# A change to a kernel

A Trainium2 kernel in raw Bass. Each change is traced through the code before it is run; then its result is given, and at the end why.

## The inputs

The reference program's inputs, by name, type and shape:

~~~text
x: float32 [3125, 64]
src: int32 [100000]
dst: int32 [100000]
edge_attr_128: float32 [100000, 128]
edge_attr_64: float32 [100000, 64]
edge_type_32: int32 [100000]
L0_gnn_relation_weight: float32 [32, 64, 64]
L0_gnn_res_w1: float32 [64, 64]
L0_gnn_res_w2: float32 [64, 64]
L2_gnn_W_f: float32 [256, 64]
L2_gnn_b_f: float32 [64]
L2_gnn_W_s: float32 [256, 64]
L2_gnn_b_s: float32 [64]
L3_gnn_W1l: float32 [64, 320]
L3_gnn_b1l: float32 [320]
L3_gnn_W1r: float32 [64, 320]
L3_gnn_b1r: float32 [320]
L3_gnn_att1: float32 [5, 64]
L3_gnn_bias1: float32 [64]
L3_gnn_W2l: float32 [64, 320]
L3_gnn_b2l: float32 [320]
L3_gnn_W2r: float32 [64, 320]
L3_gnn_b2r: float32 [320]
L3_gnn_att2: float32 [5, 64]
L3_gnn_bias2: float32 [64]
L3_gnn_Wfc: float32 [64, 64]
L3_gnn_bfc: float32 [64]
~~~

## The kernel

This version passes the check below. Parts that the changes do not touch are left out, as marked.

~~~python
from contextlib import ExitStack, contextmanager
import concourse.bass as bass
from concourse import mybir
P = 128
N, D = 3125, 64
E = 100000
R = 32
H = 5
HD = H * D
DE = 128
NB = N // 125
NR = P * NB
J = 784
EP = P * J
# ... lines 15 to 17 left out
K = 28
NCH = J // K
CE = 128
CH = EP // CE
# ... lines 22 to 26 left out
S = NT * TS
SP = 95
SQ = S // SP
assert S >= CH + N // WD + 1 and SP * SQ == S and NB % WD == 0
EG = 4
CW = P * EG
NC = EP // CW
WN = NB
NWIN = N // WN
WC = WN * H
LP, LQ = 108, 3
LS = LP * LQ
U = 6
FP = 16
assert LS >= NC + NWIN + 1 and LS % (2 * U) == 0 and NC % 2 == 0
WR = 42
ZC = D + 2
ZH = H * ZC
TR = ZH + D
KC = 12
# ... lines 47 to 50 left out
CR, CQ = 112, J // 112
PN, BP = 4, 8
# ... lines 53 to 61 left out
class Chain:
    def __init__(self, eng, sem):
        self.eng, self.sem, self.n, self.turn = eng, sem, 0, None
    def count(self):
        return self.n if self.turn is None else self.turn + self.n
    def mark(self, ins):
        self.n += 1
        ins.then_inc(self.sem, 1)
        return self.count()
    def wait(self, at=None):
        self.eng.wait_ge(self.sem, self.count() if at is None else at)
    def link(self, ins):
        self.mark(ins)
        self.wait()
    def begin(self, i, each):
        self.before, self.each, self.turn = self.n, each, i * each
    def end(self, turns):
        assert self.n - self.before == self.each, (self.n - self.before, self.each)
        self.n = self.before + self.each * turns
        self.turn = None
class Space:
# ... lines 83 to 85 left out
    def sb(self, name, shape, dt=f32):
        return self.ctx.enter_context(self.nc.sbuf_tensor(self.own(name), shape, dt))
    def ps(self, name, shape, dt=f32):
        return self.ctx.enter_context(self.nc.psum_tensor(self.own(name), shape, dt))
    def sem(self, name):
        self.sems.append(self.ctx.enter_context(self.nc.semaphore(self.own(name))))
        return self.sems[-1]
# ... lines 93 to 110 left out
def setup(nc, g, a):
# ... lines 112 to 120 left out
    g.idxEnd, g.idxCar = g.sb("idxEnd", [P, NB], i32), g.sb("idxCar", [P, NB], i32)
    g.idxStart, g.row0 = g.sb("idxStart", [P, NB], i32), g.sb("row0", [P, 1], i32)
    with phase(nc) as s:
# ... lines 124 to 131 left out
        cleared = s.sem("cleared")
# ... lines 133 to 206 left out
def first_tables(nc, g, a):
# ... lines 208 to 211 left out
    PT = NP // CR
    with phase(nc) as t:
# ... lines 214 to 224 left out
        last, last_i = t.sb("last", [CR, CQ]), t.sb("last_i", [CR, CQ], i32)
# ... lines 226 to 234 left out
        first_i, first = t.sb("first_i", [CH // 7, 7], i32), t.sb("first", [CH // 7, 7])
        ones, iotaI = t.sb("ones", [P, P]), t.sb("iotaI", [P, P], i32)
        diag = t.sb("diag", [CH // 7, 7, CH // 7])
        win, begin = t.sb("win", [P, CH]), t.sb("begin", [P, CH])
# ... lines 239 to 241 left out
        before = t.sb("before", [P, max(SQ, PT) + 1, CH], bf16)
# ... lines 243 to 252 left out
        with nc.Block() as block:
# ... lines 254 to 310 left out
            def _(pe):
                for b in range(NB):
# ... lines 313 to 317 left out
                    for h in range(2):
                        if b >= 1:
                            pe.wait_ge(half_out[h], b)
                        for q in range(2):
                            end = pe.matmul(psH[:, h, q * 512:(q + 1) * 512], xT[:, b % 2, :],
                                            w[:, (2 * h + q) * 512:(2 * h + q + 1) * 512], start=True, stop=True)
                        end.then_inc(half_made[h], 1)
                    if b == 1:
                        pe.wait_ge(wide, 1)
                        for q in range(7):
                            at = (q % 4) * (CH // 7)
                            end = pe.matmul(psX[:, q // 4, at:at + CH // 7], ones[0:CH // 7, :], diag[:, q, :],
# ... lines 330 to 333 left out
                for q in range(CQ):
                    end = pe.transpose(psX[:, q // 4, (q % 4) * CR:(q % 4 + 1) * CR], hps[:, q, :], g.ident[0:CR, 0:CR])
# ... lines 336 to 463 left out
class Tiles:
    GS = 4
    NG = (TS + GS - 1) // GS
# ... lines 467 to 470 left out
        self.hot = s.sb("hot", [P, 2, 2 * TS, P], bf16)
        self.tile = s.sb("tile", [P, 2, NB, TC], bf16)
        self.ps, self.iota = s.ps("psA", [P, self.RING, 512]), s.ps("ps_iota", [P, P])
# ... lines 474 to 478 left out
        at = bass.ds(tile * TS, TS) if not isinstance(tile, int) else slice(tile * TS, (tile + 1) * TS)
# ... lines 480 to 514 left out
        at = bass.ds(before * P, P) if not isinstance(before, int) else slice(before * P, (before + 1) * P)
# ... lines 516 to 519 left out
def relation_rows(nc, g, a):
    M = NP // BP // NCH
    PC, W = M * BP, BP * CE
# ... lines 523 to 525 left out
    with phase(nc) as s:
        stage, rows = s.sb("stage_i", [P, 2, K], i32), s.sb("rows_s", [P, 2, K, 2 * D])
        locs, near = s.sb("pair_loc", [P, 2, PC * CE], bf16), s.sb("near", [P, 2, W], bf16)
        hot, window = s.sb("pair_hot", [P, 2, W]), s.sb("window", [P, 2, BP, D])
# ... lines 530 to 533 left out
        two = lambda name: [s.sem(f"{name}{k}") for k in range(2)]
        locs_in, window_in, run_out, t_out, x_out = (two(n) for n in ("locs_in", "window_in", "run_out", "t_out", "x_out"))
        dve_c, copied, staged, numbered, laned, told = (
            s.sem(n) for n in ("dve_c", "copied", "staged", "numbered", "laned", "told"))
# ... lines 538 to 541 left out
        with nc.Block() as block:
# ... lines 543 to 552 left out
                def turn(i, first, last):
                    for k in range(2):
                        x = i * 2 + k
                        base = nc.values_load_multi_w_load_instructions(
                            g.pair_base[0:1, bass.ds(x * M, M)], engines=[mybir.EngineType.SP], min_val=0, max_val=NR // PN - BP,
                            skip_runtime_bounds_check_because="bounded where the table is made")[1]
                        for m in range(M):
                            n = k * M + m
                            sp.wait_ge(paired, batch(i, n) + 1)
                            sp.dma_start(window[:, n % 2], blocks[:, bass.ds(base[m], BP), 0:D]).then_inc(window_in[n % 2], 16)
                            if m == 2:
                                if not (last and k == 1):
                                    sp.wait_ge(hot_ready, x * M + 1)
                                    load_locs(x + 1, 1 - k)
                                if not (first and k == 0):
                                    tiles.store(sp, i * TB + (2 * k - 1), 1)
                            if m == 4 and not (first and k == 0):
                                store_runs(x - 1, 1 - k)
                            if m == 6:
                                tiles.store(sp, i * TB + 2 * k, 0)
# ... lines 573 to 595 left out
            def _(pe):
                tiles.pe_begin(pe)
                pe.sem_inc(paired, 2)
                with pe.Fori(0, NCH // 2) as i:
                    for n in range(2 * M):
# ... lines 601 to 612 left out
                        for at in (2 * m, 2 * m + 1):
                            r, part = 2 * k + at // Tiles.NG, at % Tiles.NG
# ... lines 615 to 618 left out
            def _(act):
# ... lines 620 to 632 left out
                def turn(i, last):
                    for n in range(2 * M):
                        k, m = divmod(n, M)
                        if n + 1 < 2 * M:
                            pair_hots(i, n + 1)
                        elif not last:
                            pair_hots(i + 1, 0)
                        for at in (2 * m, 2 * m + 1):
                            r, part = 2 * k + at // Tiles.NG, at % Tiles.NG
                            tiles.move(act, i * TB + r, r, part, i * (TB // 2) + r // 2)
                        if m == M - 1:
                            x = i * 2 + k
                            act.wait_ge(got[k], i * (16 * K) + 16 * K)
                            act.dma_start(g.t_rows.rearrange("p (j c) -> p j c", c=D)[:, bass.ds(x * K, K), :],
                                          rows[:, k, :, 0:D]).then_inc(t_out[k], 16)
                            act.dma_start(g.x_src.rearrange("(j p) c -> p j c", p=P)[:, bass.ds(x * K, K), :],
                                          rows[:, k, :, D:2 * D]).then_inc(x_out[k], 16)
# ... lines 650 to 659 left out
            def _(v):
# ... lines 661 to 680 left out
                before = c.n
# ... lines 682 to 694 left out
def relation_scores(nc, g):
    B, HK = 4, K // 2
    TURNS = NCH // B
    with phase(nc) as s:
# ... lines 699 to 708 left out
        hot, counted = ([s.sem(f"{n}{k}") for k in range(2)] for n in ("hot", "counted"))
        made, dve, degrees, total, before, sq, sqd = (
# ... lines 711 to 722 left out
        with nc.Block() as block:
# ... lines 724 to 752 left out
                def turn(i, last):
                    for k in range(B):
                        x = i * B + k
                        act.wait_ge(summed, x + (B + 1))
                        act.activation(ef[:, k], ef[:, k], ACT.Tanh).then_inc(tanh, 1)
                        if not last:
                            load_dst(act, mybir.EngineType.Activation, x + B, k, HK)
# ... lines 760 to 765 left out
            def _(v):
# ... lines 767 to 785 left out
                def add(i, k):
                    v.wait_ge(ef_in[k], i * 16 + 16)
                    v.wait_ge(z_in[k], i * (16 * K) + 16 * K)
                    v.tensor_tensor(ef[:, k], ef[:, k], dst_z[:, k], ALU.add).then_inc(summed, 1)
# ... lines 790 to 798 left out
                def turn(i, last):
                    for k in range(B):
                        if k + 1 < B:
                            add(i, k + 1)
                        elif not last:
                            add(i + 1, 0)
                        count(i, k)
                        reduce(i, k)
# ... lines 807 to 816 left out
                for h in range(2):
                    v.wait_ge(turned, h + 1)
                    lo, hi = (0, 4) if h == 0 else (4, CQ)
                    end = v.tensor_copy(rows[:, lo:hi, :], psS[0:CR, h, 0:(hi - lo) * CE].rearrange("r (q e) -> r q e", e=CE))
                end.then_inc(moved, 1)
                deg, cum, tot, start, has = (w[:, n, :] for n in range(5))
                t1, q, cross, end, t2 = (w[:, n, :] for n in range(5, 10))
# ... lines 824 to 858 left out
            def _(pe):
# ... lines 860 to 873 left out
                for q in range(CQ):
                    end = pe.transpose(psS[0:CR, q // 4, (q % 4) * CE:(q % 4 + 1) * CE], sj[:, q * CR:(q + 1) * CR], g.ident[:, :])
# ... lines 876 to 880 left out
def carry_over(nc, g, s, heads, first, last, out, combine):
# ... lines 882 to 885 left out
    ps = s.ps("ps_carry", [P, 2, P])
    pt = s.ps("ps_carried", [P, 2, D])
    ready, turned, scanned, back, chain = (s.sem(f"carry_{n}") for n in ("ready", "turned", "scanned", "back", "chain"))
# ... lines 889 to 973 left out
def scan_columns(v, out, data, prev, cont, first, last):
    for f in range(first, last):
        end = v.tensor_tensor_scan(out[:, :, f], cont, data[:, :, f], prev[:, f:f + 1], ALU.mult, ALU.add)
# ... lines 977 to 983 left out
        self.scanned, self.ready = s.sem("scanned"), s.sem("ready")
# ... lines 985 to 1006 left out
    def turn(self, act, i, k):
        act.wait_ge(self.scanned, i * 2 + k + 3)
        act.wait_ge(self.free[k], i + 1)
        act.activation(self.run[:, k], self.sums[:, k].rearrange("p c j -> p j c"), ACT.Copy).then_inc(self.ready, 1)
# ... lines 1011 to 1022 left out
def weighted_sums(nc, g):
    with phase(nc) as s:
# ... lines 1025 to 1028 left out
        dve_c, weighted, relaid, firsts = s.sem("dve_c"), s.sem("weighted"), s.sem("relaid"), s.sem("firsts")
        zero, zeroed, zeros = s.sb("zero_rows", [P, (EP + NR) * D // P // 16]), s.sem("zeroed"), s.sem("zeros_stored")
        with nc.Block() as block:
# ... lines 1032 to 1040 left out
            def _(v):
                c = Chain(v, dve_c)
                sums.dve_begin(c, v)
                def weigh(i, k):
                    c.link(v.tensor_copy(ws[:, k, :], g.score[:, 0, bass.ds((i * 2 + k) * K, K)]))
                    v.wait_ge(got[k], i * 16 + 16)
                    v.tensor_tensor(rows[:, k], rows[:, k], ws[:, k, :].unsqueeze(2).to_broadcast([P, K, D]),
                                    ALU.mult).then_inc(weighted, 1)
# ... lines 1049 to 1062 left out
                def turn(i, last):
                    weigh(i, 1)
                    scan(i, 0)
                    if not last:
                        weigh(i + 1, 0)
                    scan(i, 1)
                weigh(0, 0)
                before = c.n
# ... lines 1071 to 1095 left out
                def turn(i, last):
                    relay(i, 1)
                    sums.turn(act, i, 0)
                    if not last:
                        relay(i + 1, 0)
                    sums.turn(act, i, 1)
# ... lines 1102 to 1113 left out
        self.part, self.carried = s.sb("part", [P, NB, D]), s.sb("carried", [P, 2, D])
# ... lines 1115 to 1127 left out
    def add(self, v):
        v.wait_ge(self.got_e, 16 * NB)
        v.wait_ge(self.got_c, 16 * NB)
        v.tensor_tensor(self.out[:, :, :], self.out[:, :, :], self.part[:, :, :], ALU.add).then_inc(self.chain, 1)
        v.wait_ge(self.chain, 1)
# ... lines 1133 to 1182 left out
def node_linear(nc, g, srcs, weights, out):
    with phase(nc) as s:
        S, nout = len(srcs), out.shape[3]
# ... lines 1186 to 1189 left out
        turned, ready, made, evac = (s.sem(n) for n in ("turned", "ready", "made", "evac"))
# ... lines 1191 to 1218 left out
def layernorm(v, c, data, tmp, stat, var_ready, std_ready, at=1):
# ... lines 1220 to 1229 left out
def root(act, stat, var_ready, std_ready, at=1):
    act.wait_ge(var_ready, at)
    act.activation(stat[:, 2, :], stat[:, 1, :], ACT.Sqrt).then_inc(std_ready, 1)
def relation_output(nc, g, a, nbh):
    with phase(nc) as s:
# ... lines 1235 to 1238 left out
        ps = s.ps("psw", [D, 2, D])
# ... lines 1240 to 1279 left out
        self.later, self.last = t.sb("later", [TC, TC]), t.sb("last", [TC, TC])
# ... lines 1281 to 1290 left out
        later, last, mine, equal, cross = self.later, self.last, self.mine, self.equal, self.cross
# ... lines 1292 to 1417 left out
def add_norm(nc, g, terms, first=None):
# ... lines 1419 to 1433 left out
def put_nodes(nc, g, h):
    with phase(nc) as s:
        put, sent, got = s.sem("put"), s.pool_sem(g, 0), s.pool_sem(g, 1)
        with nc.Block() as block:
# ... lines 1438 to 1441 left out
            def _(pool):
# ... lines 1443 to 1446 left out
                pool.indirect_dma_start(g.row_start[:, :], None, g.table,
                                        bass.IndirectOffsetOnAxis(g.row0[:, 0:1], 0)).then_inc(got, 16)
# ... lines 1449 to 1472 left out
def gated_convolution(nc, g, a):
    G = 4
    NG = K // G
    SPR = 4
    with phase(nc) as s:
# ... lines 1478 to 1496 left out
        gate, core = s.sb("gate", [P, 4, G, D]), s.ps("core", [P, 2, G, D])
# ... lines 1498 to 1500 left out
        two = lambda name: [s.sem(f"{name}{k}") for k in range(2)]
        loaded_s, loaded_e, spread = (two(n) for n in ("starts_in", "ea_in", "spread"))
        got = [s.pool_sem(g, k) for k in range(2)]
        dve_c, pool_c, staged, w_in = s.sem("dve_c"), s.sem("pool_c"), s.sem("staged"), s.sem("w_in")
# ... lines 1505 to 1508 left out
        with nc.Block() as block:
# ... lines 1510 to 1526 left out
                def turn(i, last):
                    load_edges(i, 0)
                    load_starts(i, 1)
                    load_edges(i, 1)
                    if not last:
                        load_starts(i + 1, 0)
                    sums.store(sp, i, 0)
                    sp.wait_ge(sums.stored[0], i * 16 + 16)
                    sp.sem_inc(sums.free[0], 1)
# ... lines 1536 to 1581 left out
            def _(act):
# ... lines 1583 to 1587 left out
                def turn(i, first):
                    for n in range(2 * NG + 2):
                        if n == 4 and not first:
                            sums.turn(act, i - 1, 1)
                            sums.store(act, i - 1, 1)
                        if n == NG + 5:
                            sums.turn(act, i, 0)
                            act.wait_ge(sums.stored[1], i * 16 + 16)
                            act.sem_inc(sums.free[1], 1)
                        if n < 2 * NG:
                            act.wait_ge(turned, grp(i, 0, n) + ahead)
                            act.wait_ge(made, grp(i, 0, n) + (ahead - 2))
                            act.activation(bothT[:, n % 2], psB[:, n % 2], ACT.Copy).then_inc(both_out, 1)
                        if 1 <= n <= 2 * NG:
                            q = n - 1
                            act.wait_ge(made, grp(i, 0, q) + ahead)
                            if q >= 4:
                                act.wait_ge(low, grp(i, 0, q - 4) + 1)
                            act.activation(la[:, q % 4], psZ[:, q % 4], ACT.Abs).then_inc(chained, 1)
                            act.wait_ge(chained, i * (4 * NG) + 2 * q + 1)
                            act.activation(la[:, q % 4], la[:, q % 4], ACT.Exp, scale=-1.0).then_inc(chained, 1)
                            act.wait_ge(chained, i * (4 * NG) + 2 * q + 2)
                            act.activation(la[:, q % 4], la[:, q % 4], ACT.Ln, bias=1.0).then_inc(logs, 1)
                        if n >= 2:
                            q = n - 2
                            act.wait_ge(low, grp(i, 0, q) + 1)
                            act.activation(gate[:, q % 4], gate[:, q % 4], ACT.Exp).then_inc(sig, 1)
# ... lines 1615 to 1621 left out
            def _(v):
# ... lines 1623 to 1628 left out
                def spread_starts(i, k, part, parts):
# ... lines 1630 to 1633 left out
                    end = scan_columns(v, both[:, k], starts[:, k], both[:, 1 - k, K - 1, 0:D], cont_row,
# ... lines 1635 to 1649 left out
                def turn(i, last):
                    for n in range(2 * NG + 3):
                        if 0 <= n - 1 < SPR:
                            spread_starts(i, 1, n - 1, SPR)
                        if 0 <= n - NG - 1 < SPR and not last:
                            spread_starts(i + 1, 0, n - NG - 1, SPR)
                        if n >= 3:
                            multiply(i, n - 3)
                        if 1 <= n <= 2 * NG:
                            q = n - 1
                            v.wait_ge(logs, grp(i, 0, q) + 1)
                            if q >= 2:
                                v.wait_ge(multiplied, grp(i, 0, q - 2))
                            v.scalar_tensor_tensor(gate[:, q % 4], psZ[:, q % 4, :, 0:D], 0.0, la[:, q % 4, :, 0:D],
                                                   ALU.min, ALU.subtract)
                            v.scalar_tensor_tensor(core[:, q % 2], psZ[:, q % 4, :, D:2 * D], 0.0, la[:, q % 4, :, D:2 * D],
                                                   ALU.max, ALU.add).then_inc(low, 1)
                spread_starts(0, 0, 0, 1)
                before = c.n
# ... lines 1669 to 1712 left out
def window_steps(g, a, t, psW, psT):
    first_i, first = t.sb("wfirst_i", [NC // 2, 2], i32), t.sb("wfirst", [NC // 2, 2])
    ones, iotaI = t.sb("wones", [P, P]), t.sb("wiotaI", [P, WN], i32)
    diag, begin = t.sb("wdiag", [NC // 2, 2, NC // 2]), t.sb("wbegin", [P, NC])
    chunk_i, step_i = t.sb("wchunk_i", [P, 2, NC // 2], i32), t.sb("wstep_i", [LP, LQ], i32)
    before = t.sb("wbefore", [LP, LQ, NC], bf16)
    step, ch, chI = t.sb("wstep", [LP, LQ]), t.sb("wch", [LP, LQ]), t.sb("wchI", [LP, 2, LQ], i32)
    raw, loc = t.sb("wraw", [LP, LQ, CW], i32), t.sb("wloc", [LP, LQ, CW])
    loaded, made, dve, spread, wide, chosen, rows_in, ready, turned, kept, back = (
        t.sem(n) for n in ("loaded", "made", "dve", "spread", "wide", "chosen", "rows_in", "ready", "turned", "kept", "back"))
# ... lines 1723 to 1734 left out
    def prepare(pool):
        pool.memset(ones[:, :], 1.0).then_inc(made, 1)
        pool.iota(iotaI[:, :], pattern=[[1, WN]], base=0, channel_multiplier=0).then_inc(made, 1)
        pool.iota(chunk_i[:, :, :], pattern=[[1, 2], [2, NC // 2]], base=0, channel_multiplier=0).then_inc(made, 1)
        pool.iota(step_i[:, :], pattern=[[LP, LQ]], base=0, channel_multiplier=1).then_inc(made, 1)
    def gather(pool):
        pool.wait_ge(chosen, 1)
        for q in range(LQ):
            pool.indirect_dma_start(raw[:, q, :], None, a["dst"].rearrange("(c e) -> c e", e=CW),
                                    bass.IndirectOffsetOnAxis(chI[:, 0, q:q + 1], 0)).then_inc(got, 16)
        pool.wait_ge(got, LQ * 16)
        pool.sem_inc(rows_in, 1)
    def tensor(pe):
# ... lines 1748 to 1752 left out
        pe.wait_ge(ready, 1)
# ... lines 1754 to 1757 left out
    def vector(v):
# ... lines 1759 to 1788 left out
        v.sem_inc(ready, 1)
# ... lines 1790 to 1795 left out
def edge_tables(g, a, t, psP, psT):
# ... lines 1797 to 1805 left out
    part = t.sb("epart", [P, 1])
# ... lines 1807 to 1812 left out
    upto_out, upto_in, parted, counted, chosen, rows_in, ready, turned, tab, back = (
        t.sem(n) for n in ("upto_out", "upto_in", "parted", "counted", "chosen", "rows_in", "ready", "turned", "tab", "back"))
# ... lines 1815 to 1819 left out
    def sync(sp):
# ... lines 1821 to 1827 left out
        sp.wait_ge(ready, 1)
# ... lines 1829 to 1840 left out
    def gather(pool):
        pool.wait_ge(chosen, 1)
        pool.indirect_dma_start(dstX_i[:, :], None, a["dst"].rearrange("(c e) -> c e", e=CE),
                                bass.IndirectOffsetOnAxis(cx_i[:, 0:1], 0)).then_inc(got, 16)
        pool.indirect_dma_start(srcX_i[:, :], None, a["src"].rearrange("(c e) -> c e", e=CE),
                                bass.IndirectOffsetOnAxis(cx_i[:, 0:1], 0)).then_inc(got, 16)
        pool.wait_ge(got, 32)
        pool.sem_inc(rows_in, 1)
    def tensor(pe):
# ... lines 1850 to 1859 left out
        pe.wait_ge(ready, 1)
        pe.transpose(psT[:, 4, 0:XC], srcXF[:, :], g.ident[0:XC, 0:XC])
        pe.transpose(psT[:, 4, XC:2 * XC], locX[:, :], g.ident[0:XC, 0:XC]).then_inc(turned, 1)
    def vector(v):
# ... lines 1864 to 1920 left out
        v.sem_inc(ready, 1)
# ... lines 1922 to 1926 left out
def gat_edges(nc, g, h, selfs):
    G = 2
    NG = KC // G
    SLOTS = 4
    KS = 2 * KC // SLOTS
    GS = KS // G
    with phase(nc) as s:
# ... lines 1934 to 1936 left out
        locs, hot = s.sb("locs", [3 * WR, 2, KC * CE], bf16), s.sb("hot_t", [3 * WR, 2, KC * CE], bf16)
# ... lines 1938 to 1940 left out
        psZ = s.ps("psZ", [P, 4, G, 512])
        two = lambda name: [s.sem(f"{name}{k}") for k in range(2)]
        locs_in, sent, tab_put = (two(n) for n in ("locs_in", "sent", "tab_put"))
# ... lines 1944 to 1946 left out
        dve_c, staged, put, parts_in, cleared = (
            s.sem(n) for n in ("dve_c", "staged", "x_put", "parts_in", "cleared"))
        hot_made, made, added, prod, scored, neared = (s.sem(n) for n in ("hot_made", "made", "added", "prod", "scored", "neared"))
# ... lines 1950 to 1953 left out
        pick = lambda at: nc.values_load_multi_w_load_instructions(
            g.firsts[0:1, bass.ds(at, KC)], engines=[mybir.EngineType.PE], min_val=0, max_val=NWR - 1,
# ... lines 1956 to 1958 left out
        with nc.Block() as block:
            @block.sync
            def _(sp):
# ... lines 1962 to 1971 left out
                sp.wait_ge(cleared, 1)
# ... lines 1973 to 1981 left out
                def store(i, k, last):
# ... lines 1983 to 1985 left out
                    sp.dma_start(g.x_src.rearrange("(j p) c -> p j c", p=P)[:, bass.ds(i * (SLOTS * KS) + k * KS, KS), :],
                                 rows[:, k, :, ZH:TR]).then_inc(stored[k], 16)
                load_locs(0, 0)
                with sp.Fori(0, NK // 2 - 1) as i:
# ... lines 1990 to 2001 left out
            def _(pool):
                pool.memset(parts[:, whole, :], 0.0).then_inc(cleared, 1)
# ... lines 2004 to 2008 left out
                with pool.Fori(0, NK // 2) as i:
                    for k in range(SLOTS):
# ... lines 2011 to 2014 left out
                        for j in range(KS):
                            pool.indirect_dma_start(rows[:, k, j, :], None, g.node_rows,
                                                    bass.IndirectOffsetOnAxis(stage[:, k, j:j + 1], 0)).then_inc(got[k], 16)
            @block.tensor
            def _(pe):
# ... lines 2020 to 2035 left out
                with pe.Fori(0, NK // 2) as i:
                    for n in range(2 * NG):
                        k, m = divmod(n, NG)
                        if m == 0:
                            at = pick((i * 2 + k) * KC)
                            pe.wait_ge(hot_made, i * 2 + k + 3)
                        pe.wait_ge(prod, grp(i, n))
                        for j in range(G):
                            col = m * G + j
                            last = pe.matmul(psZ[:, n % 4, j, 0:ZH], hot[:, k, col * CE:(col + 1) * CE], parts[:, bass.ds(at[col], 1), :].rearrange("p o c -> p (o c)"),
# ... lines 2046 to 2048 left out
            def _(act):
                for b in range(NB):
# ... lines 2051 to 2053 left out
                    act.activation(xT[0:D, b % 2, :], psZ[0:D, 3, b % 2, 0:P], ACT.Copy).then_inc(n_ready, 1)
# ... lines 2055 to 2058 left out
                    act.activation(tab[:, b % 2, :], psZ[:, 0, b % 2, 0:ZH], ACT.Copy).then_inc(n_tab, 1)
                    if b >= 2:
                        act.wait_ge(sent[b % 2], 16 * (b // 2))
                    act.activation(x3[:, b % 2, 0, :], psZ[:, 1, b % 2, 0:ZH], ACT.Copy).then_inc(n_high, 1)
                act.sem_inc(hot_made, 2)
                with act.Fori(0, NK // 2) as i:
                    for k in range(2):
# ... lines 2066 to 2070 left out
                        act.activation(hot[:, k, :], near[:, :], ACT.Relu, bias=1.0, scale=-1.0).then_inc(hot_made, 1)
            @block.vector
            def _(v):
                c = Chain(v, dve_c)
# ... lines 2075 to 2087 left out
                def turn(i, last):
                    for n in range(2 * NG + 2):
                        if n < 2 * NG:
                            k, m = divmod(n, NG)
                            v.wait_ge(made, grp(i, n) + 2 * NG)
                            slot, at = divmod(n, GS)
                            if at == 0:
                                v.wait_ge(got[slot], i * (16 * KS) + 16 * KS)
                            here = psZ[:, n % 4, :, 0:ZH]
                            v.tensor_tensor(here, here, rows[:, slot, at * G:(at + 1) * G, 0:ZH], ALU.add).then_inc(added, 1)
                        if 1 <= n <= 2 * NG:
                            q = n - 1
                            v.wait_ge(added, grp(i, q))
                            if q % GS == GS - 1:
                                v.sem_inc(used[q // GS], 1)
                            v.wait_ge(scored, grp(i, q))
                            v.scalar_tensor_tensor(lz[:, q % 2], psZ[:, q % 4, :, 0:ZH], 0.0,
                                                   att.unsqueeze(1).to_broadcast([P, G, ZH]), ALU.max, ALU.mult).then_inc(prod, 1)
                        if n >= 2:
                            q = n - 2
                            k, m = divmod(q, NG)
                            v.wait_ge(prod, grp(i, q) + 4)
                            v.tensor_reduce(sc[:, k, m * G:(m + 1) * G, :], lz[:, q % 2].rearrange("p g (h c) -> p g h c", c=ZC),
                                            X, ALU.add).then_inc(scored, 1)
                            if m == NG - 1:
                                v.wait_ge(scored, grp(i, q) + 2)
                                c.link(v.tensor_copy(g.sj[:, :, bass.ds((i * 2 + k) * KC, KC)], sc[:, k].rearrange("p j h -> p h j")))
# ... lines 2115 to 2118 left out
                before = c.n
                with v.Fori(0, NK // 2 - 1) as i:
                    c.begin(i, 2)
                    c.turn = i * 2 + before
                    c.n = 0
                    turn(i, False)
                    c.n += before
                c.end(NK // 2 - 1)
                turn(NK // 2 - 1, True)
def gat_scores(nc, g):
    with phase(nc) as s:
        sxT, rowsE = s.sb("sxT", [XC, H, CE]), s.sb("rowsE", [CR, H, CQ, CE])
        psX, psS = s.ps("psX", [P, 2, 512]), s.ps("psS", [P, 4, 512])
        chain, turned, extra, merged, stored = (s.sem(n) for n in ("chain", "x_turned", "extra", "merged", "e_stored"))
        moved = [s.sem(f"moved{n}") for n in range(2)]
        with nc.Block() as block:
            @block.vector
            def _(v):
                c = Chain(v, chain)
# ... lines 2138 to 2158 left out
            def _(act):
                act.wait_ge(turned, 1)
                act.activation(sxT[:, 0:4, :], psX[0:XC, 0, :].rearrange("x (h e) -> x h e", h=4), ACT.Copy).then_inc(extra, 1)
                act.activation(sxT[:, 4, :], psX[0:XC, 1, 0:CE], ACT.Copy).then_inc(extra, 1)
                for n in range(0, 2 * H, 2):
                    act.wait_ge(merged, n + 1)
                    act.activation(rowsE[:, n // 2, 0:4, :].rearrange("r q e -> r (q e)"), psS[0:CR, n % 4, 0:4 * CE], ACT.Copy).then_inc(moved[0], 1)
# ... lines 2166 to 2180 left out
def gat_peaks(nc, g):
    with phase(nc) as s:
# ... lines 2183 to 2185 left out
        peaks, weight = s.sb("peaks_e", [P, J, H]), s.sb("weight_e", [P, J, H])
        chain, found, shifted, copied, exped, kept = (
            s.sem(n) for n in ("chain", "found", "shifted", "copied", "exped", "kept"))
        with nc.Block() as block:
            @block.vector
            def _(v):
                c = Chain(v, chain)
# ... lines 2193 to 2196 left out
                    c.link(v.tensor_tensor_scan(run[:, 0, :], pen[:, 0, :], g.score[:, h, :], -BIG, ALU.add, ALU.max))
                    c.link(v.tensor_tensor(run[:, 1, :], run[:, 0, :], g.isend[:, :], ALU.mult))
                    c.link(v.tensor_tensor_scan(total[:, h, ::-1], g.notend[:, ::-1], run[:, 1, ::-1], 0.0, ALU.mult, ALU.add))
                    c.mark(v.tensor_copy(ends[:, 0, h:h + 1], total[:, h, 0:1]))
                    c.link(v.tensor_copy(ends[:, 1, h:h + 1], total[:, h, J - 1:J]))
        carry_over(nc, g, s, H, ends[:, 0, :], ends[:, 1, :], carried[:, :, :], ALU.max)
        with nc.Block() as block:
            @block.vector
            def _(v):
                c = Chain(v, chain)
                c.n = 3 + 5 * H
                for n in range(2):
                    for h in range(H):
                        c.mark(v.scalar_tensor_tensor(total[:, h, :], pen[:, 1 + n, :], carried[:, n, h:h + 1],
                                                      total[:, h, :], ALU.add, ALU.max))
                    c.wait()
                v.sem_inc(found, 1)
                c.link(v.tensor_tensor(g.score[:, :, :], g.score[:, :, :], total[:, :, :], ALU.subtract))
                v.sem_inc(shifted, 1)
            @block.scalar
            def _(act):
                act.wait_ge(found, 1)
                act.activation(peaks[:, :, :].rearrange("p j h -> p h j"), total[:, :, :], ACT.Copy).then_inc(copied, 1)
                act.wait_ge(shifted, 1)
                act.activation(weight[:, :, :].rearrange("p j h -> p h j"), g.score[:, :, :], ACT.Exp).then_inc(exped, 1)
            @block.sync
            def _(sp):
                rows = lambda t: t.rearrange("(p j) h -> p (j h)", p=P)
                sp.wait_ge(copied, 1)
                sp.dma_start(rows(g.peaks[0:EP, :]), peaks[:, :, :].rearrange("p j h -> p (j h)")).then_inc(kept, 16)
                sp.wait_ge(exped, 1)
# ... lines 2228 to 2274 stand in the diff
                for k in range(2):
                    pe.sem_inc(stepped[k], 1)
                with pe.Fori(0, turns) as i:
# ... lines 2278 to 2284 stand in the diff
                                                 start=e == 0, stop=e == EG - 1)
# ... lines 2286 to 2336 stand in the diff
        prod, part = s.sb("prod", [P, 2, 2, HD]), s.sb("part", [P, NB, D])
        xl = s.sb("xl", [P, NB, ZH])
        xl_in = [s.sem(f"xl_in{n}") for n in range(NB // 5)]
        ps = s.ps("ps_out", [P, 4, 512])
        turned, cleared, chain, ready, exped, made, weighed = (
            s.sem(n) for n in ("den_in", "cleared", "chain", "ready", "exped", "made", "weighed"))
        flat = lambda t: t.rearrange("p b h -> p (b h)")
        with nc.Block() as block:
            @block.sync
            def _(sp):
                for n in range(NB // 5):
                    sp.dma_start(xl[:, 5 * n:5 * n + 5, :],
                                 g.node_rows.rearrange("(p b) c -> p b c", b=NB)[:, 5 * n:5 * n + 5, 0:ZH]).then_inc(xl_in[n], 16)
                sp.wait_ge(cleared, 1)
                sp.dma_start(flat(den[0:NWIN]), acc[D:D + 1, 0:NWIN * WC].rearrange("o (w f) -> o w f", f=WC)).then_inc(turned, 16)
            @block.tensor
            def _(pe):
                for b in range(NB):
                    if b >= 4:
                        pe.wait_ge(weighed, 3 * (b - 3))
                    for h in range(H):
                        last = pe.matmul(ps[0:NWIN, b % 4, h * D:(h + 1) * D], acc[:, b * H + h:NWIN * WC:WC],
                                         g.wlb[0:D + 1, h * D:(h + 1) * D], start=True, stop=True)
                    last.then_inc(made, 1)
            @block.scalar
            def _(act):
                act.wait_ge(ready, 1)
                act.activation(w[:, 0:2], w[:, 0:2], ACT.Exp).then_inc(exped, 1)
            @block.vector
            def _(v):
                c = Chain(v, chain)
                v.memset(den[:, :, :], 0.0).then_inc(cleared, 1)
                r, es, m, q = (w[:, n] for n in range(4))
                c.link(v.tensor_tensor(peak[:, :, :], peak[:, :, :], g.pen_node[:, :].unsqueeze(2).to_broadcast([P, NB, H]), ALU.add))
                c.link(v.tensor_tensor(m, peak[:, :, :], selfs[:, :, :], ALU.max))
                c.mark(v.tensor_tensor(r, peak[:, :, :], m, ALU.subtract))
                c.link(v.tensor_tensor(es, selfs[:, :, :], m, ALU.subtract))
                v.sem_inc(ready, 1)
# ... lines 2375 to 2385 left out
                for b in range(NB):
                    if b >= 2:
                        v.wait_ge(weighed, 3 * (b - 1))
                    v.wait_ge(made, b + 1)
                    v.tensor_tensor(heads(prod[0:NWIN, b % 2, 0, :]), heads(ps[0:NWIN, b % 4, 0:HD]), over(r[0:NWIN, b, :]),
                                    ALU.mult).then_inc(weighed, 1)
                    if b % 5 == 0:
                        v.wait_ge(xl_in[b // 5], 16)
                    v.tensor_tensor(heads(prod[:, b % 2, 1, :]), xl[:, b, :].rearrange("p (h c) -> p h c", h=H)[:, :, 0:D], over(es[:, b, :]), ALU.mult).then_inc(weighed, 1)
                    v.wait_ge(weighed, 3 * b + 2)
                    v.tensor_reduce(part[:, b, :], prod[:, b % 2].rearrange("p n (h c) -> p c n h", h=H), mybir.AxisListType.XY,
                                    ALU.add).then_inc(weighed, 1)
                v.wait_ge(weighed, 3 * NB)
                c.link(v.tensor_tensor(part[:, :, :], part[:, :, :], g.bias[:, :].unsqueeze(1).to_broadcast([P, NB, D]), ALU.add))
                c.link(v.tensor_scalar(out[:, :, :], part[:, :, :], 0.0, None, ALU.max))
def gat_layer(nc, g, a, layer, h, out):
    with phase(nc) as s:
        g.layer = s
        gat_weights(nc, g, a, layer)
        selfs, peak = s.sb("selfs", [P, NB, H]), s.sb("peak", [P, NB, H])
# ... lines 2406 to 2413 left out
        with phase(nc) as t:
            acc = t.sb("acc", [D + 1, (NWIN + 1) * WC])
            gat_sums(nc, g, acc, peak)
            gat_output(nc, g, acc, peak, selfs, out)
def build(nc, a, out):
# ... lines 2419 to 2423 left out
    g.x_src = scratch("x_src", (JX * P, D))
    g.scanned = scratch("scanned", (EP + P, D))
# ... lines 2426 to 2429 left out
    g.start_rows = scratch("start_rows", (EP + NR, D))
    g.peaks = scratch("peaks", (EP + P, H))
    g.edge_weight = scratch("edge_weight", (EP, H))
    g.node_rows, g.score_rows = scratch("node_rows", (NR, TR)), scratch("score_rows", (H, EP))
# ... lines 2434 to 2437 left out
    g.step_table = nc.dram_tensor("step_table", (2, LS), i32, kind="Internal").ap()
# ... lines 2439 to 2443 left out
    with g.ctx:
# ... lines 2445 to 2448 left out
        with phase(nc) as s:
            g.score = s.sb("score", [P, 1, J])
            with phase(nc) as t:
                g.hot = g.pairs = t
# ... lines 2453 to 2457 left out
        with phase(nc) as s:
# ... lines 2459 to 2463 left out
            with phase(nc) as t:
                copied = t.sem("copied")
                with nc.Block() as block:
                    @block.vector
                    def _(v):
                        v.tensor_copy(y[:, :, :], g.x[:, :, :]).then_inc(copied, 1)
                        v.wait_ge(copied, 1)
# ... lines 2471 to 2474 left out
        g.dloc, g.iota25 = g.sb("dloc", [P, LS, EG], bf16), g.sb("iota25", [P, WN], bf16)
        g.steps = g.sb("steps", [1, 2, LS], i32)
# ... lines 2477 to 2516 left out
def kernel(**inputs):
# ... lines 2518 to 2522 left out
    for short, name in _INS.items():
        v = np.ascontiguousarray(inputs[name])
        if short in _EDGES:
            pad = np.full((EP - E,) + v.shape[1:], _EDGES[short], v.dtype)
# ... lines 2527 to 2537 left out
~~~

## The check

Each version is built for the chip and then run in the instruction-level simulator with its race detector on. The run must end, and the outputs must be finite and agree with the reference within bounds. A version can fail by a data race, a semaphore race, a deadlock, NaN or inf, wrong values, a read of memory that it has not written, or a refusal by the build. The simulator fills memory that was never written with NaN and refuses most reads of bytes that still belong to an earlier tile.

## Change 1, to the kernel above

~~~diff
--- before.py
+++ after.py
@@ -2228,47 +2228,97 @@
                 sp.dma_start(rows(g.edge_weight), weight[:, :, :].rearrange("p j h -> p (j h)")).then_inc(kept, 16)
                 sp.wait_ge(kept, 32)
 def gat_sums(nc, g, acc, peak):
+    PIECE, AHEAD, OWN = 28, 2, 4
     with phase(nc) as s:
         xs, aw = s.sb("xs", [P, 2, U, EG, 80]), s.sb("aw", [P, 2, U, EG * H])
-        hot, A = s.sb("hotw", [P, 2, U * EG, WN], bf16), s.sb("A", [P, 2, U * EG, WC])
+        weights = s.sb("weights", [P, NC, EG * H])
+        A, part = s.sb("A", [P, 2, U * EG, WC]), s.sb("part_w", [D + 1, 2, U * WC])
+        hot = s.ps("hotw", [P, 2, U * EG, WN])
         ps = s.ps("ps_steps", [P, 2, 2, 512])
         two = lambda name: [s.sem(f"{name}{k}") for k in range(2)]
-        got_x, got_a, stepped = two("x_in"), two("a_in"), two("stepped")
-        ready, dve_c, marked, weighed, added = (s.sem(n) for n in ("ready", "dve_c", "marked", "weighed", "added"))
+        got_x, stepped = two("x_in"), two("stepped")
+        ready, marked, weighed, copied, added, laid = (
+            s.sem(n) for n in ("ready", "marked", "weighed", "copied", "added", "laid"))
+        cleared, piece_in = s.sem("cleared"), [s.sem(f"weights_in{n}") for n in range(2)]
         got_p = s.pool_sem(g, 0)
         turns = LS // (2 * U)
+        assert NC % PIECE == 0 and 2 * U * AHEAD <= PIECE
         slot = lambda k, j: ps[0:D + 1, k, j // 4, (j % 4) * WC:(j % 4 + 1) * WC]
         pick = lambda engine, n, at: nc.values_load_multi_w_load_instructions(
-            g.steps[0:1, n, bass.ds(at, U)], engines=[engine], min_val=0, max_val=NC - 1 if n == 0 else NWIN * WC,
+            g.steps[0:1, n, bass.ds(at, 2 * U)], engines=[engine], min_val=0, max_val=NC - 1 if n == 0 else NWIN * WC,
             skip_runtime_bounds_check_because="clamped where the table is made")[1]
+        def load_x(eng, k, j, at):
+            eng.dma_start(xs[:, k, j, :, 0:D],
+                          g.x_src[0:EP, :].rearrange("(c p e) d -> c p e d", p=P, e=EG)[bass.ds(at, 1)].rearrange("o p e d -> (o p) e d")
+                          ).then_inc(got_x[k], 16)
         with nc.Block() as block:
             @block.sync
             def _(sp):
+                for n in range(NC // PIECE):
+                    sp.dma_start(weights[:, n * PIECE:(n + 1) * PIECE, :],
+                                 g.edge_weight.rearrange("(c p e) h -> p c (e h)", p=P, e=EG)[:, n * PIECE:(n + 1) * PIECE, :]
+                                 ).then_inc(piece_in[min(n, 1)], 16)
                 sp.wait_ge(ready, 1)
                 with sp.Fori(0, turns) as i:
+                    at = pick(mybir.EngineType.SP, 0, i * (2 * U))
                     for k in range(2):
-                        at = pick(mybir.EngineType.SP, 0, (i * 2 + k) * U)
                         sp.wait_ge(stepped[k], i + 1)
-                        for j in range(U):
-                            sp.dma_start(xs[:, k, j, :, 0:D],
-                                         g.x_src[0:EP, :].rearrange("(c p e) d -> c p e d", p=P, e=EG)[bass.ds(at[j], 1)].rearrange("o p e d -> (o p) e d")
-                                         ).then_inc(got_x[k], 16)
+                        for j in range(OWN):
+                            load_x(sp, k, j, at[k * U + j])
             @block.scalar
             def _(act):
-                with act.Fori(0, turns) as i:
+                act.sem_inc(copied, 2)
+                def lay(x, k, at):
+                    act.wait_ge(weighed, x + 1)
+                    for j in range(U):
+                        act.activation(aw[:, k, j, :].unsqueeze(1), weights[:, bass.ds(at[k * U + j], 1), :], ACT.Copy).then_inc(laid, 1)
+                def copy(i, k):
+                    act.wait_ge(stepped[k], i + 2)
+                    act.wait_ge(added, i * (2 * U) + k * U + 1)
+                    act.activation(part[:, k, 0:4 * WC], ps[0:D + 1, k, 0, 0:4 * WC], ACT.Copy)
+                    act.activation(part[:, k, 4 * WC:U * WC], ps[0:D + 1, k, 1, 0:(U - 4) * WC], ACT.Copy).then_inc(copied, 1)
+                def turn(i, first):
+                    at = pick(mybir.EngineType.Activation, 0, i * (2 * U))
                     for k in range(2):
-                        at = pick(mybir.EngineType.Activation, 0, (i * 2 + k) * U)
-                        act.wait_ge(weighed, i * 2 + k + 1)
-                        for j in range(U):
-                            act.dma_start(aw[:, k, j, :],
-                                          g.edge_weight.rearrange("(c p e) h -> c p (e h)", p=P, e=EG)[bass.ds(at[j], 1)].rearrange("o p f -> (o p) f")
-                                          ).then_inc(got_a[k], 16)
+                        lay(i * 2 + k, k, at)
+                        if first:
+                            act.wait_ge(stepped[k], 1)
+                        else:
+                            copy(i - 1, k)
+                        for j in range(OWN, U):
+                            load_x(act, k, j, at[k * U + j])
+                act.wait_ge(ready, 1)
+                act.wait_ge(piece_in[0], 16)
+                for n in range(AHEAD):
+                    turn(n, n == 0)
+                act.wait_ge(piece_in[1], (NC // PIECE - 1) * 16)
+                with act.Fori(AHEAD, turns) as i:
+                    turn(i, False)
+                for k in range(2):
+                    copy(turns - 1, k)
             @block.gpsimd
             def _(pool):
                 pool.memset(xs[:, :, :, :, D:D + 1], 1.0).then_inc(ready, 1)
-                for b in range(NB):
-                    pool.indirect_dma_start(peak[:, b, :], None, g.peaks,
-                                            bass.IndirectOffsetOnAxis(g.idxEnd[:, b:b + 1], 0)).then_inc(got_p, 16)
+                pool.sem_inc(added, 2 * U)
+                pool.wait_ge(cleared, 1)
+                def turn(i):
+                    at = pick(mybir.EngineType.Pool, 1, i * (2 * U))
+                    for k in range(2):
+                        pool.wait_ge(copied, i * 2 + k + 3)
+                        for j in range(U):
+                            here = acc[:, bass.ds(at[k * U + j], WC)]
+                            pool.wait_ge(added, i * (2 * U) + k * U + (j + 2 * U))
+                            pool.tensor_tensor(here, here, part[:, k, j * WC:(j + 1) * WC], ALU.add).then_inc(added, 1)
+                for n in range(NB // 2):
+                    turn(n)
+                    for b in (2 * n, 2 * n + 1):
+                        pool.indirect_dma_start(peak[:, b, :], None, g.peaks,
+                                                bass.IndirectOffsetOnAxis(g.idxEnd[:, b:b + 1], 0)).then_inc(got_p, 16)
+                pool.indirect_dma_start(peak[:, NB - 1, :], None, g.peaks,
+                                        bass.IndirectOffsetOnAxis(g.idxEnd[:, NB - 1:NB], 0)).then_inc(got_p, 16)
+                with pool.Fori(NB // 2, turns) as i:
+                    turn(i)
+                pool.wait_ge(added, LS + 2 * U)
                 pool.wait_ge(got_p, 16 * NB)
             @block.tensor
             def _(pe):
@@ -2278,7 +2328,7 @@
                     for k in range(2):
                         pe.wait_ge(got_x[k], i * (16 * U) + 16 * U)
                         pe.wait_ge(weighed, i * 2 + k + 3)
-                        pe.wait_ge(added, i * 2 + k + 1)
+                        pe.wait_ge(copied, i * 2 + k + 1)
                         for j in range(U):
                             for e in range(EG):
                                 last = pe.matmul(slot(k, j), xs[:, k, j, e, 0:D + 1], A[:, k, j * EG + e, :],
@@ -2286,51 +2336,30 @@
                         last.then_inc(stepped[k], 1)
             @block.vector
             def _(v):
-                c = Chain(v, dve_c)
                 v.sem_inc(weighed, 2)
-                v.sem_inc(added, 2)
-                c.link(v.memset(acc[:, :], 0.0))
-                def mark(at, k):
-                    v.tensor_tensor(hot[:, k], g.dloc[:, bass.ds(at, U) if not isinstance(at, int) else slice(at, at + U), :].rearrange("p s n -> p (s n)").unsqueeze(2).to_broadcast([P, U * EG, WN]),
+                v.memset(acc[:, :], 0.0).then_inc(cleared, 1)
+                def mark(x, k):
+                    v.tensor_tensor(hot[:, k], g.dloc[:, bass.ds(x * U, U), :].rearrange("p s n -> p (s n)").unsqueeze(2).to_broadcast([P, U * EG, WN]),
                                     g.iota25[:, :].unsqueeze(1).to_broadcast([P, U * EG, WN]), ALU.is_equal).then_inc(marked, 1)
                 def weigh(i, k):
-                    v.wait_ge(got_a[k], i * (16 * U) + 16 * U)
+                    v.wait_ge(laid, i * (2 * U) + (k + 1) * U)
                     v.wait_ge(marked, i * 2 + k + 1)
                     v.wait_ge(stepped[k], i + 1)
                     v.tensor_tensor(A[:, k].rearrange("p f (n h) -> p f n h", h=H),
                                     hot[:, k].unsqueeze(3).to_broadcast([P, U * EG, WN, H]),
                                     aw[:, k].rearrange("p s (n h) -> p (s n) h", h=H).unsqueeze(2).to_broadcast([P, U * EG, WN, H]),
                                     ALU.mult).then_inc(weighed, 1)
-                def add(i, k):
-                    at = pick(mybir.EngineType.DVE, 1, (i * 2 + k) * U)
-                    v.wait_ge(stepped[k], i + 2)
-                    for j in range(U):
-                        here = acc[:, bass.ds(at[j], WC)]
-                        c.link(v.tensor_tensor(here, here, slot(k, j), ALU.add))
-                    v.sem_inc(added, 1)
-                def turn(i, k, first, last):
-                    weigh(i, k)
-                    if not last:
-                        v.wait_ge(weighed, i * 2 + k + 2)
-                        mark((i * 2 + k + 1) * U, 1 - k)
-                    if not first:
-                        add(i if k else i - 1, 1 - k)
+                def turn(i, last):
+                    for k in range(2):
+                        weigh(i, k)
+                        if not (last and k == 1):
+                            v.wait_ge(weighed, i * 2 + k + 2)
+                            mark(i * 2 + k + 1, 1 - k)
                 mark(0, 0)
-                before = c.n
-                turn(0, 0, True, False)
-                turn(0, 1, False, False)
-                first = c.n - before
-                with v.Fori(1, turns - 1) as i:
-                    c.begin(i - 1, 2 * U)
-                    c.turn = (i - 1) * (2 * U) + before + first
-                    c.n = 0
-                    turn(i, 0, False, False)
-                    turn(i, 1, False, False)
-                    c.n += before + first
-                c.end(turns - 2)
-                turn(turns - 1, 0, False, False)
-                turn(turns - 1, 1, False, True)
-                add(turns - 1, 1)
+                with v.Fori(0, turns - 1) as i:
+                    turn(i, False)
+                turn(turns - 1, True)
+                v.wait_ge(weighed, 2 * turns + 2)
 def gat_output(nc, g, acc, peak, selfs, out):
     with phase(nc) as s:
         den, w = s.sb("den", [P, NB, H]), s.sb("w_node", [P, 4, NB, H])
~~~

### Trace

1. Hunks in order.
- Buffers: `weights` [P,196,20] f32 is new. `part_w` [65,2,750] is new. `hot` moves from bf16 SBUF to f32 PSUM [P,2,24,25].
- Semaphores: `copied`, `laid`, `cleared`, `piece_in` arrive; `got_a` and `dve_c` go; `added` is now counted per step.
- SP loads `weights` in 7 pieces and four of every six `xs` slots.
- ACT copies weights rows to `aw`, copies PSUM to `part`, and loads the other two `xs` slots.
- Pool now adds `part` into `acc` and interleaves the 25 `peak` gathers.
- PE waits on `copied` instead of `added`.
- DVE keeps only mark and weigh, and clears `acc`.

2. Constants. NB=25, EP=100352, NC=196, NWIN=125, WC=125, LS=324, U=6, so turns=27. 196=7*28 and 2*6*2=24<=28, so both asserts in `assert NC % PIECE == 0 and 2 * U * AHEAD <= PIECE` hold.

3. PSUM. `hot` takes 2*24*25*4=4800 bytes, and `ps` takes 2*2*512*4=8192. Together 12992 of 16384; rounding `hot` to banks gives 3+4=7 banks. Would `ps` start on a bank? The raw allocator's rounding is not in the printed lines, so this stays a small doubt. With whole banks, `hot` is touched only by DVE, and each slot (four at 0..499, two at 0..249 of the second bank) stays in one bank.

4. Operand rules. `mark` writes f32 to PSUM, 4 bytes wide. `weigh` reads one PSUM tensor (`hot`) and one SBUF tensor (`aw`), which keeps to the limit of one PSUM input for VectorE in the Trainium skill's "PSUM — Partial Sum Buffer". Pool's add uses `acc` and `part`, both SBUF. ACT reads PSUM and writes SBUF. All legal.

5. Weights pieces. ACT waits `piece_in[0]`>=16, one DMA, before turns 0 and 1. These use 24 steps; a step table that advances by at most one chunk per step stays under 28, though the table's lines are left out. Before the loop it waits for (7-1)*16=96, all six other DMAs. No partial count is used.

6. `aw` reuse. `lay(x)` waits `weighed`>=x+1. With the initial 2, that means x-1 weighs done, so weigh x-2 is finished with the same half. Weigh (i,k) waits `laid`>=12i+6(k+1); at (0,0) 6, at (13,1) 168, at (26,1) 324. All six rows are present each time.

7. `hot` reuse. `mark(x+1, 1-k)` waits `weighed`>=x+2, meaning x weighs done, through index x-1, the last reader of that half. Ordered. Weigh's `marked`>=x+1 covers the write. `A` is guarded by `stepped[k]`>=i+1, which with the initial 1 means PE turn i-1 is done.

8. `xs` reuse. SP waits `stepped[k]`>=i+1. ACT at i=0 waits 1; at i>0 it passes through `copy(i-1, k)` with `stepped[k]`>=i+1. Each turn and half adds 6*16=96 to `got_x[k]` from both queues, and PE takes the full 96(i+1). Loads of the next turn cannot start before PE has used this one, so no mixed count. Column D comes from the memset, behind `ready`.

9. PE against ACT in `ps`. PE (i,k) waits `copied`>=2i+k+1; initial 2 leaves 2i+k-1 copies done, through index 2(i-1)+k. The half is emptied. ACT copies after `stepped[k]`>=i+2, PE turn i done. Two activations per copy and only the second increments; the Trainium skill calls the ScalarE queue strict FIFO, so the second's completion stands behind the first.

10. ACT against Pool in `part`: are all reads of a half over before it is overwritten? Pool begins with `pool.sem_inc(added, 2 * U)`, 12. Number the adds m=12i+6k+j; after add m, `added` is 13+m. `copy(i, k)` overwrites all of `part[:, k, 0:750]`, last read by turn i-1's six adds, m=12(i-1)+6k+0..5. The last brings `added` to 12i+6k+6.
The line is `act.wait_ge(added, i * (2 * U) + k * U + 1)`, that is 12i+6k+1.
- Trip copy(0,0): threshold 1, met by the seed; nothing was read before. Harmless.
- Trip copy(1,0): threshold 13, reached when m=0 finishes. Adds 1..5 reading `part[:,0,125:750]` may be running or not begun.
- Middle, copy(13,1): threshold 163; needed 168.
- Last, copy(26,1): threshold 319; needed 324.
The wait covers only the first of six readers.

11. Could another edge close it? `stepped[k]`>=i+2 comes from PE, whose waits are `got_x`, `weighed`, `copied`. `weighed` comes from DVE, waiting on `laid`, `marked`, `stepped`. `laid` and `copied` come from ACT itself. None waits for Pool beyond its start. `ready` is raised once by the memset, and `got_p` is awaited only by Pool. So `added` is the sole edge back from Pool, and it is short by five adds. Pool's own chain `pool.wait_ge(added, ... + (j + 2 * U))` orders adds among themselves only; add 1 starts after add 0, exactly when ACT is released. The opposite direction, `copied`>=2i+k+3, is correct.

12. Effect. ACT's first activation writes columns 0..499 and its second 500..749, while Pool still has 125..749 of the older turn to read. The accesses are unordered; values might survive if Pool keeps ahead, but a detector of ordering sees the overlap from copy(1,0), the first loop trip at i=2.

13. Remaining places. Deadlock: ACT at turn i needs weigh (i-1) and PE (i-1), whose inputs ACT issued in turn i-1; the chain moves. Pool needs copy (i,k), which ACT issues in turn i+1 or in the tail. Pool's final wait is 324+12=336, equal to its total. Gathers: 12 turns give b=0..23, then 24, for 25*16=400. DVE ends at 2*27+2=56. `acc` is cleared by DVE and Pool waits `cleared`; later adds are chained. SBUF grows by 15680+6000-2400 bytes, and the total cannot be formed from the printed lines.

14. Weighing. The shortfall of `added` is certain in the ordering and appears every turn from copy(1,0) on. The unseen SBUF total and the PSUM bank rounding are only possible build or layout faults. The forecast is a data race on `part_w` between ACT's copy and Pool's adds.

Verdict before the run: it fails with a data race (chance of passing: 5 in 100).

### Result

The version failed with a data race.

~~~text
RaceCondition: Single-core race (core 0)
WRITE(part_w) without proper synchronization with prior op READ(part_w) which is Pool instruction #2754, but this WRITE is only synchronized with Pool instructions through #2753.
Prior Instruction I-15096 :  PL TensorTensor out=[dt.float32@acc_set:R[Pool_tmp_15099][[15750, 65], [1, 125]]] in=[dt.float32@acc_set:R[Pool_tmp_15099][[15750, 65], [1, 125]], dt.float32@part_w_set+125:[[1500, 65], [1, 125]]] op=AluOpType.add  update:S[added_2]++1
Current Instruction I-14975 : ACT Activation wait:S[added_2]>=R[Activation_tmp_14972] out=[dt.float32@part_w_set:[[1500, 65], [1, 500]]] in=[dt.float32@ps_steps_set:[[2048, 65], [1, 500]], 0, 1, 0] func=ActivationFunctionType.Copy 
~~~

## Trying a fix

Step 10 found it. The message's WRITE is the first activation of `copy`, columns 0..499 of `part_w`; its READ, Pool #2754 at offset 125, is add j=1, while `added` covers only #2753, add j=0. The repaired threshold must count all six adds: `(k + 1) * U`.

~~~diff
--- before.py
+++ after.py
@@ -2275,5 +2275,5 @@
                 def copy(i, k):
                     act.wait_ge(stepped[k], i + 2)
-                    act.wait_ge(added, i * (2 * U) + k * U + 1)
+                    act.wait_ge(added, i * (2 * U) + (k + 1) * U)
                     act.activation(part[:, k, 0:4 * WC], ps[0:D + 1, k, 0, 0:4 * WC], ACT.Copy)
                     act.activation(part[:, k, 4 * WC:U * WC], ps[0:D + 1, k, 1, 0:(U - 4) * WC], ACT.Copy).then_inc(copied, 1)
~~~

The threshold becomes 12i+6k+6, the count after the last add that reads the half; Pool's adds are chained, so later increments are ordered. `copy(0, k)` asks for 6 or 12, both met by the seed of 12; `copy(26, 1)` asks for 324 of 336. The awaited adds need only the previous turn's copies, so no cycle forms. The run stopped in the loop's first trips, so a fault in later turns or wrong values remains the main risk; a pass is likely. Chance of passing: 87 in 100.

The patched version passed the check.

The pass confirms the new threshold: in the simulator, and not on a chip, each overwrite of a half of `part` follows the six adds that read it. The patch cures the fault. It gives up only the overlap of `copy` with the last five of those adds, which was the race itself. The other parts of the change, such as `hot` in PSUM, the `weights` pieces and the split loads, were run only together with it.

## Why change 1 failed

An overwrite has to be ordered after the last reader of its bytes. Here `added` was the only edge back from Pool, so the wait had to count the last add, seed included. Before the change `gat_sums` had no `part`: DVE added straight from PSUM with linked adds and raised `added` once after all six.

A chip would be exposed too: the Trainium skill ("Trainium Architecture — The Big Picture") says engines run in parallel, synchronized only through semaphores. ACT could replace partial sums that Pool has yet to add.

The trace in hindsight. Step 10 decided it, and step 11 ruled out any other edge back from Pool; both hold.

Step 5 rested on the left-out step table, and steps 3 and 13 left the PSUM bank layout and the SBUF total open. The patched version passes with the same buffers and piece waits, so the space suffices for the build, and the check finds no fault in the piece waits. The pass does not show where the banks begin. The chip's behaviour is not run.

To carry over. When a wait on a count guards the reuse of a buffer, as here where `added` went from one increment per batch to one per step, check that the wait reaches the value left by the last reader, seed included, or that another edge orders the overwrite after that reader.
